# A change to a kernel

A Trainium2 kernel in Tile for eight cores. Each change is traced through the code before it is run; then its result is given, and at the end why.

## The inputs

From the reference program:

~~~python
kernel_name = 'mk_xattn_ffn_d1_seqx_r8_a8bc39'
~~~

The reference program's inputs, by name, type and shape, before any split over the cores:

~~~text
x: bfloat16 [8, 128, 256]
ctx_2048: bfloat16 [8, 128, 256]
L0_xattn_Wh: bfloat16 [2, 128, 128]
L0_xattn_wg_w: bfloat16 [256, 256]
L0_xattn_wo_w: bfloat16 [256, 256]
L0_xattn_gn_gamma: bfloat16 [256]
L0_xattn_gn_beta: bfloat16 [256]
L0_ffn_gate_w: bfloat16 [64, 256]
L0_ffn_w_gate_up: bfloat16 [64, 352, 256]
L0_ffn_w_down: bfloat16 [64, 256, 176]
L0_ffn_ws_gate_up: bfloat16 [704, 256]
L0_ffn_ws_down: bfloat16 [256, 352]
~~~

## The kernel

This version passes the check below.

~~~python
import numpy as np
import concourse.bass as bass
from concourse import mybir
BF = mybir.dt.bfloat16
F32 = mybir.dt.float32
ACTF = mybir.ActivationFunctionType
ALU = mybir.AluOpType
AX = mybir.AxisListType
CORES = ("core_a", "core_b", "hbm")
B, S, D, HD, H = 8, 128, 256, 128, 2
SL = 16
FF = 176
SLOTS = 32
def input_shard_spec():
    return {
        "x": (None, CORES, None),
        "L0_ffn_w_gate_up": (CORES, None, None),
        "L0_ffn_w_down": (CORES, None, None),
    }
def _mask_table():
    gam = 1.0 - 2.0 ** (-5.0 - np.arange(H, dtype=np.float64))
    idx = np.arange(S, dtype=np.float64)
    expo = idx[None, :] - idx[:, None]
    d = np.where(expo[None] <= 0, gam[:, None, None] ** expo[None], 0.0)
    dn = d / np.sqrt(d.sum(-1))[:, None, :] / np.sqrt(float(HD))
    m = dn.transpose(2, 0, 1)
    m = m.reshape(S, H, 8, SL).transpose(2, 0, 1, 3).reshape(8 * S, 1, H * SL)
    return np.concatenate([m, -m], axis=1).astype(np.float32)
ET = mybir.EngineType
def kernel(tc, ins, outs):
    nc = tc.nc
    with tc.sbuf_pool(name="sb", bufs=1) as sb, tc.psum_pool(name="ps", bufs=7) as ps, tc.psum_pool(name="psc", bufs=1) as psc:
        with tc.manual_schedule():
            _kernel(nc, tc, ins, outs, sb, ps, psc)
def _kernel(nc, tc, ins, outs, sb, ps, psc):
    out = outs[0]
    x_d, ctx_d = ins["x"], ins["ctx_2048"]
    wh_d, wg_d, wo_d = ins["L0_xattn_Wh"], ins["L0_xattn_wg_w"], ins["L0_xattn_wo_w"]
    gam_d, bet_d = ins["L0_xattn_gn_gamma"], ins["L0_xattn_gn_beta"]
    gate_d = ins["L0_ffn_gate_w"]
    wgu_d, wdn_d = ins["L0_ffn_w_gate_up"], ins["L0_ffn_w_down"]
    wsgu_d, wsdn_d = ins["L0_ffn_ws_gate_up"], ins["L0_ffn_ws_down"]
    mask_d = nc.inline_tensor(_mask_table(), name="decay_mask")
    V, A, P, SP = nc.vector, nc.scalar, nc.gpsimd, nc.sync
    mm = nc.tensor.matmul
    tp = nc.tensor.transpose
    def T(shape, dt, name):
        return sb.tile(shape, dt, name=name)
    def psf(name):
        return ps.tile([128, 512], F32, name=name, tag="bank")
    def psb(name):
        return ps.tile([128, 1024], BF, name=name, tag="bank")
    def cp(eng, dst, src):
        (A.copy if eng == "A" else V.tensor_copy)(dst, src)
    xall = T([128, 8, D], BF, "xall")
    rall = T([128, 8, 8], BF, "rall")
    z = T([128, 4, 2, 2, D], BF, "z")
    fin = T([128, B, D], BF, "fin")
    xs = T([128, D], BF, "xs")
    kn = T([128, B, D], BF, "kn")
    wh = T([128, H, HD], BF, "wh")
    wg = T([128, 2, D], BF, "wg")
    wo = T([128, 2, D], BF, "wo")
    gat2 = T([128, D], BF, "gat2")
    maskt = T([128, 2, H * SL], F32, "maskt")
    na = T([128, 8, D], BF, "na")
    nb = T([128, 8, D], BF, "nb")
    ncc = T([128, 8, D], BF, "ncc")
    dn = T([128, 8, 2, FF], BF, "dn")
    wsn = T([88, 8, D], BF, "wsn")
    wsd = T([128, 2, 352], BF, "wsd")
    gb = T([128, 2, 2], BF, "gb")
    ident = T([128, 128], BF, "ident")
    ones = T([128, 128], BF, "ones")
    A.dma_start(out=wh[:], in_=wh_d[:, :, :].rearrange("h d e -> d h e"))
    SP.dma_start(out=xs[:], in_=x_d[:, :, :].rearrange("b s d -> (b s) d"))
    A.dma_start(out=kn[:, 0:4], in_=ctx_d[0:4].rearrange("b t d -> t b d"))
    SP.dma_start(out=kn[:, 4:8], in_=ctx_d[4:8].rearrange("b t d -> t b d"))
    P.memset(ones[:], 1.0)
    P.affine_select(ident[:], ones[:], pattern=[[-1, 128]], compare_op=ALU.is_equal, fill=0.0, base=0, channel_multiplier=1)
    with nc.allow_non_contiguous_dma(reason="512 scalars"):
        P.dma_start(out=gb[:, 0], in_=gam_d[:].rearrange("(c p) -> p c", p=128))
        P.dma_start(out=gb[:, 1], in_=bet_d[:].rearrange("(c p) -> p c", p=128))
    P.memset(ncc[32:64], 0.0)
    pid = nc.sync.partition_id()
    SP.dma_start(out=wg[:], in_=wg_d[:, :].rearrange("(c p) n -> p c n", p=128))
    SP.dma_start(out=maskt[:], in_=mask_d[bass.ds(pid * 128, 128), :, :])
    SP.dma_start(out=wo[:], in_=wo_d[:, :].rearrange("(c p) n -> p c n", p=128))
    SP.dma_start(out=gat2[:], in_=gate_d[:, :].unsqueeze(0).to_broadcast([2, 64, D]))
    SP.dma_start(out=na[:], in_=wgu_d[:, 0:128, :].rearrange("e f h -> f e h"))
    SP.dma_start(out=nb[:], in_=wgu_d[:, FF:FF + 128, :].rearrange("e f h -> f e h"))
    SP.dma_start(out=wsn[:], in_=wsgu_d[:, :].rearrange("(c p) h -> p c h", p=88))
    SP.dma_start(out=ncc[0:48], in_=wgu_d[:, 128:FF, :].rearrange("e f h -> f e h"))
    SP.dma_start(out=ncc[64:112], in_=wgu_d[:, FF + 128:2 * FF, :].rearrange("e f h -> f e h"))
    SP.dma_start(out=dn[:], in_=wdn_d[:, :, :].rearrange("e (p t) f -> p e t f", t=2))
    SP.dma_start(out=wsd[:], in_=wsdn_d[:, :].rearrange("(p t) f -> p t f", t=2))
    lt = T([128, 128], BF, "lt")
    iot = T([128, SLOTS, 16], BF, "iot")
    zer = T([128, HD], BF, "zer")
    slot = T([128, 2], F32, "slot")
    sidx = T([128, 2], mybir.dt.int32, "sidx")
    vone = T([128, 1], BF, "vone")
    eps = T([128, 1], F32, "eps")
    dum = T([128, 1], F32, "dum")
    V.memset(vone[:], 1.0 / D)
    V.memset(eps[:], 1e-5)
    eps3 = T([128, 1], F32, "eps3")
    V.memset(eps3[:], 1e-3)
    V.memset(zer[:], 0.0)
    A.activation(dum[:], eps[:], ACTF.Sqrt)
    P.iota(sidx[:], pattern=[[0, 2]], base=0, channel_multiplier=1)
    P.iota(iot[:], pattern=[[1, SLOTS], [0, 16]], base=1, channel_multiplier=0, allow_small_or_imprecise_dtypes=True)
    P.affine_select(lt[:], ones[:], pattern=[[1, 128]], compare_op=ALU.is_gt, fill=0.0, base=0, channel_multiplier=-1)
    a1s = [T([112, 512], BF, f"a1_{q}") for q in range(4)]
    for q in range(2):
        P.memset(a1s[q][:], 0.0)
    gbf = T([128, 2], F32, "gbf")
    P.tensor_copy(gbf[:], gb[:, 0])
    cctx = tc.collective(replica_groups=[list(range(8))], shared_outs=[xall[:], rall[:], z[:], fin[:]], sems=9)
    cc = cctx.__enter__()
    pc = psc.tile([128, 512], F32, name="p_c")
    def warm(n):
        for _ in range(n):
            mm(pc[:, 0:128], ones[:], ones[:], start=True, stop=True)
    wgt = T([128, 8, 2, 384], BF, "wgt")
    wd0 = T([128, 8, D], BF, "wd0")
    wd1 = T([112, 8, D], BF, "wd1")
    wst = T([128, 2, 8, 88], BF, "wst")
    wsdt = T([88, 4, D], BF, "wsdt")
    def p_gu(src, n, lo, c, g):
        def go(eng):
            pp = psb(f"p_gu{lo}_{c}{g}")
            for i in range(4):
                tp(pp[:, i * n:(i + 1) * n], src[0:n, 4 * g + i, c * 128:(c + 1) * 128], ident[0:n, 0:n])
            cp(eng, wgt[:, 4 * g:4 * g + 4, c, lo:lo + n], pp[:, 0:4 * n].rearrange("p (e f) -> p e f", e=4))
        return go
    def p_dn(q, k):
        def go(eng):
            pp = psb(f"p_dn{q}{k}")
            lo, n, dst = (0, 128, wd0) if k == 0 else (64, 112, wd1)
            for i in range(4):
                tp(pp[0:n, i * 128:(i + 1) * 128], dn[:, 2 * q + i // 2, i % 2, lo:lo + n], ident[:])
            cp(eng, dst[:, 2 * q:2 * q + 2], pp[0:n, 0:512].rearrange("p (e f) -> p e f", e=2))
        return go
    def p_ws(c, g):
        def go(eng):
            pp = psb(f"p_ws{c}{g}")
            for i in range(4):
                tp(pp[:, i * 88:(i + 1) * 88], wsn[:, 4 * g + i, c * 128:(c + 1) * 128], ident[0:88, 0:88])
            cp(eng, wst[:, c, 4 * g:4 * g + 4], pp[:, 0:352].rearrange("p (i f) -> p i f", i=4))
        return go
    def p_wsd(g):
        def go(eng):
            pp = psb(f"p_wsd{g}")
            for i in range(4):
                tp(pp[0:88, i * 128:(i + 1) * 128], wsd[:, i % 2, (2 * g + i // 2) * 88:(2 * g + i // 2 + 1) * 88], ident[:])
            cp(eng, wsdt[:, 2 * g:2 * g + 2], pp[0:88, 0:512].rearrange("p (i f) -> p i f", i=2))
        return go
    prep = [p_gu(na, 128, 0, c, g) for g in range(2) for c in range(2)]
    prep += [p_gu(nb, 128, 128, c, g) for g in range(2) for c in range(2)]
    prep += [p_ws(c, g) for g in range(2) for c in range(2)]
    prep += [p_gu(ncc, 112, 256, c, g) for g in range(2) for c in range(2)]
    prep += [p_dn(q, k) for q in range(4) for k in range(2)]
    prep += [p_wsd(g) for g in range(2)]
    def fill(engs):
        for e in engs:
            if prep:
                prep.pop(0)(e)
    def rstd(dst, src, e):
        A.activation(dst, src, ACTF.Sqrt, bias=e[:], scale=1.0)
        V.reciprocal(dst, dst)
    def ksplit(q):
        pk = psb(f"p_kt{q}")
        for i in range(4):
            tp(pk[:, i * 128:(i + 1) * 128], kn[:, 2 * q + i // 2, (i % 2) * 128:(i % 2 + 1) * 128], ident[:])
        return pk
    kt = T([128, B, H, 128], BF, "kt")
    def kcopy(eng, q, pk):
        cp(eng, kt[:, 2 * q:2 * q + 2], pk[:, 0:512].rearrange("p (b h t) -> p b h t", b=2, h=2))
    warm(22)
    p0 = psb("p_wht")
    for h in range(H):
        tp(p0[:, h * 128:(h + 1) * 128], wh[:, h], ident[:])
    warm(5)
    wht = T([128, H, HD], BF, "wht")
    A.copy(wht[:], p0[:, 0:256].rearrange("p (h e) -> p h e", h=2))
    st = T([128, 6], F32, "ln1_st")
    V.bn_stats(st[:], xs[:])
    mv = T([128, 2], F32, "ln1_mv")
    V.bn_aggr(mv[:], st[:])
    r = T([128, 1], F32, "ln1_r")
    rstd(r[:], mv[:, 1:2], eps)
    xn = T([128, D], BF, "xn")
    V.tensor_scalar(xn[:], xs[:], mv[:, 0:1], r[:], op0=ALU.subtract, op1=ALU.mult)
    rs = T([128, H], F32, "rs")
    V.tensor_reduce(rs[:], wh[:], axis=AX.X, op=ALU.add)
    p2 = psb("p_xt")
    for h in range(H):
        tp(p2[:, h * 128:(h + 1) * 128], xn[:, h * 128:(h + 1) * 128], ident[:])
    p1 = psf("p_g")
    for h in range(H):
        mm(p1[:, h * 128:(h + 1) * 128], wht[:, h], wht[:, h], start=True, stop=True)
    xt = T([128, H, 128], BF, "xt")
    V.tensor_copy(xt[:], p2[:, 0:256].rearrange("p (h e) -> p h e", h=2))
    nrs = T([128, H], F32, "nrs")
    V.tensor_single_scalar(nrs[:], rs[:], -1.0 / D, op=ALU.mult)
    wc = T([128, H, D], BF, "wc")
    def wcen(h, g):
        V.tensor_scalar(wc[:, h, g * HD:(g + 1) * HD], wh[:, h] if g == h else zer[:], nrs[:, h:h + 1], None, op0=ALU.add)
    gm = T([128, H, HD], BF, "gm")
    A.copy(gm[:], p1[:, 0:256].rearrange("p (h e) -> p h e", h=2))
    pk0, pk1 = ksplit(0), ksplit(1)
    kcopy("A", 0, pk0)
    p3 = psf("p_u")
    for h in range(H):
        mm(p3[:, h * 128:(h + 1) * 128], gm[:, h], xt[:, h], start=True, stop=True)
    wcen(0, 0)
    kcopy("V", 1, pk1)
    pk2 = ksplit(2)
    u = T([128, H, 128], BF, "u")
    V.tensor_copy(u[:], p3[:, 0:256].rearrange("p (h e) -> p h e", h=2))
    pk3 = ksplit(3)
    kcopy("A", 2, pk2)
    kcopy("V", 3, pk3)
    p7 = psf("p_w")
    for n in range(2):
        for c in range(2):
            mm(p7[:, n * 128:(n + 1) * 128], wg[:, c, n * 128:(n + 1) * 128], xt[:, c], start=(c == 0), stop=(c == 1))
    p4 = psf("p_s")
    for h in range(H):
        for b in range(B):
            mm(p4[:, h * SL:(h + 1) * SL], kt[:, b, h], u[:, h, b * SL:(b + 1) * SL], start=(b == 0), stop=(b == B - 1))
    wcen(0, 1)
    am = T([128, 2, H * SL], F32, "am")
    V.tensor_tensor(am[:], p4[:, 0:H * SL].unsqueeze(1).to_broadcast([128, 2, H * SL]), maskt[:], op=ALU.mult)
    at = T([128, H * SL], BF, "at")
    V.scalar_tensor_tensor(at[:], am[:, 0], 1.0, am[:, 1], op0=ALU.max, op1=ALU.max)
    wr = T([128, 2, 128], BF, "wr")
    A.activation(wr[:], p7[:, 0:256].rearrange("p (n t) -> p n t", n=2), ACTF.Relu)
    wog = T([128, 2, D], BF, "wog")
    wob = T([128, 2, D], BF, "wob")
    for n in range(2):
        A.activation(wog[:, n], wo[:, n], ACTF.Copy, scale=gbf[:, n:n + 1])
    for n in range(2):
        P.tensor_scalar(wob[:, n], wo[:, n], gb[:, 1, n:n + 1], None, op0=ALU.mult)
    wcen(1, 0)
    wcen(1, 1)
    gsum = T([128, 1], F32, "gsum")
    V.tensor_reduce(gsum[:], gat2[:], axis=AX.X, op=ALU.add)
    gmean = T([128, 1], F32, "gmean")
    V.tensor_single_scalar(gmean[:], gsum[:], 1.0 / D, op=ALU.mult)
    gcen = T([128, D], F32, "gcen")
    P.tensor_scalar(gcen[:], gat2[:], gmean[:], None, op0=ALU.subtract)
    ghl = T([128, D], BF, "ghl")
    P.tensor_copy(ghl[:], gcen[:])
    P.tensor_tensor(ghl[64:128], gcen[64:128], ghl[64:128], op=ALU.subtract)
    p5 = psf("p_z")
    for h in range(H):
        for b in range(B):
            mm(p5[:, h * 128 + b * SL:h * 128 + (b + 1) * SL], kn[:, b, h * 128:(h + 1) * 128], at[:, h * SL:(h + 1) * SL], start=True, stop=True)
    zt = T([128, H, 128], BF, "zt")
    A.copy(zt[:, 1], p5[:, 128:256])
    V.tensor_copy(zt[:, 0], p5[:, 0:128])
    fill("A")
    p6 = psf("p_o")
    for n in range(2):
        for h in range(H):
            mm(p6[:, n * 128:(n + 1) * 128], wc[:, h, n * 128:(n + 1) * 128], zt[:, h], start=(h == 0), stop=(h == 1))
    p6v = p6[:, 0:256].rearrange("p (n t) -> p n t", n=2)
    pr = psf("p_wb")
    for c in range(2):
        mm(pr[:, 0:D], wr[:, c], wob[:, c], start=(c == 0), stop=(c == 1))
    fill("A")
    yt = T([128, 2, 128], BF, "yt")
    V.tensor_tensor(yt[:], p6v, wr[:], op=ALU.mult)
    sq = T([128, 2, 128], BF, "sq")
    A.activation(sq[:], p6v, ACTF.Square)
    xr = T([128, D], F32, "xr")
    V.tensor_tensor(xr[:], pr[:, 0:D], xs[:], op=ALU.add)
    pv = psf("p_var")
    for c in range(2):
        mm(pv[:, 0:1], sq[:, c], vone[:], start=(c == 0), stop=(c == 1))
    p8 = psf("p_wo")
    for c in range(2):
        mm(p8[:, 0:D], yt[:, c], wog[:, c], start=(c == 0), stop=(c == 1))
    ro = T([128, 1], F32, "gn_r")
    rstd(ro[:], pv[:, 0:1], eps3)
    fill("AA")
    x1 = T([128, D], BF, "x1")
    V.scalar_tensor_tensor(x1[:], p8[:, 0:D], ro[:], xr[:], op0=ALU.mult, op1=ALU.add)
    pg = psb("p_gt")
    for c in range(2):
        tp(pg[:, c * 128:(c + 1) * 128], ghl[:, c * 128:(c + 1) * 128], ident[:])
    px = psb("p_x1t")
    for c in range(2):
        tp(px[:, c * 128:(c + 1) * 128], x1[:, c * 128:(c + 1) * 128], ident[:])
    gt = T([128, 2, 2, 64], BF, "gt")
    A.copy(gt[:], pg[:, 0:256].rearrange("p (c k e) -> p c k e", c=2, k=2))
    x1t = T([128, 2, 128], BF, "x1t")
    A.copy(x1t[:], px[:, 0:256].rearrange("p (c t) -> p c t", c=2))
    st2 = T([128, 6], F32, "ln2_st")
    V.bn_stats(st2[:], x1[:])
    mv2 = T([128, 2], F32, "ln2_mv")
    V.bn_aggr(mv2[:], st2[:])
    r2 = T([128, 1], F32, "ln2_r")
    rstd(r2[:], mv2[:, 1:2], eps)
    x2 = T([128, D], BF, "x2")
    V.tensor_scalar(x2[:], x1[:], mv2[:, 0:1], r2[:], op0=ALU.subtract, op1=ALU.mult)
    inc = cc.remote_dma_broadcast_einops(xall[:], x2[:], remote_sem=cc.sems[0], repeat="R p f -> S p R f")
    cc.wait_inc(cc.sems[0], inc, acquire=[xall[:]])
    fill("A")
    pl = psf("p_lg")
    for c in range(2):
        for k in range(2):
            mm(pl[:, 0:64], x1t[:, c], gt[:, c, k], start=(c == 0 and k == 0), stop=(c == 1 and k == 1))
    lg = pl[:, 0:64]
    m8 = T([128, 8], F32, "m8")
    V.max(out=m8[:], in_=lg)
    msk = T([128, 64], BF, "msk")
    V.tensor_scalar(msk[:], lg, m8[:, 5:6], None, op0=ALU.is_ge)
    fill("A")
    prk = psf("p_rk")
    mm(prk[:, 0:64], lt[:], msk[:], start=True, stop=True)
    nm = T([128, 1], F32, "nm")
    V.scalar_tensor_tensor(nm[:], m8[:, 0:1], -1.0, r2[:], op0=ALU.mult, op1=ALU.mult)
    r1 = T([128, 64], BF, "r1")
    V.scalar_tensor_tensor(r1[:], prk[:, 0:64], 1.0, msk[:], op0=ALU.add, op1=ALU.mult)
    inc = cc.remote_dma_broadcast_einops(rall[:], r1[:], remote_sem=cc.sems[1], rearrange="R p (S e) -> S p R e")
    cc.wait_inc(cc.sems[1], inc, acquire=[rall[:]])
    r1e = T([128, 8, 8, 16], BF, "r1e")
    wre = T([128, 8, 8, 16], BF, "wre")
    for q in range(2, 4):
        P.memset(a1s[q][:], 0.0)
    P.tensor_copy(r1e[:], r1[:].rearrange("p (r e) -> p e r", r=8).unsqueeze(3).to_broadcast([128, 8, 8, 16]))
    ex = T([128, 64], F32, "ex")
    esum = T([128, 1], F32, "esum")
    A.activation(ex[:], lg, ACTF.Exp, bias=nm[:], scale=r2[:], accum_out=esum[:])
    dum2 = T([128, 1], F32, "dum2")
    A.activation(dum2[:], esum[:], ACTF.Silu)
    pz = psb("p_x2t")
    for c in range(2):
        tp(pz[:, c * 128:(c + 1) * 128], x2[:, c * 128:(c + 1) * 128], ident[:])
    x2t = T([128, 2, 128], BF, "x2t")
    V.tensor_copy(x2t[:], pz[:, 0:256].rearrange("p (c t) -> p c t", c=2))
    fill("VV")
    exm = T([128, 64], F32, "exm")
    s6 = T([128, 1], F32, "s6")
    V.scalar_tensor_tensor(exm[:], ex[:], 1.0, msk[:], op0=ALU.mult, op1=ALU.mult, accum_out=s6[:])
    den = T([128, 1], F32, "den")
    V.scalar_tensor_tensor(den[:], esum[:], 1e-20, s6[:], op0=ALU.mult, op1=ALU.add)
    rden = T([128, 1], F32, "rden")
    V.reciprocal(rden[:], den[:])
    wts = T([128, 8, 8], BF, "wts")
    V.tensor_scalar(wts[:].rearrange("p e r -> p r e"), exm[:].rearrange("p (r e) -> p r e", r=8), rden[:], None, op0=ALU.mult)
    P.tensor_copy(wre[:], wts[:].unsqueeze(3).to_broadcast([128, 8, 8, 16]))
    V.tensor_single_scalar(sidx[:], sidx[:], 15, op=ALU.bitwise_and)
    V.tensor_single_scalar(slot[:, 0:1], sidx[:, 0:1], 1.0, op=ALU.add)
    V.tensor_single_scalar(slot[:, 1:2], sidx[:, 1:2], 17.0, op=ALU.add)
    fill("AV" * 6)
    pd = T([128, 4, SLOTS, 8, 2], BF, "pd")
    xd = T([128, 2, 4, 8, 2, 2, 16], BF, "xd")
    y = T([128, 4, 2, 2, D], BF, "y")
    acts = {}
    def onehot(q):
        V.tensor_tensor(pd[:, q], rall[:, :, 2 * q:2 * q + 2].unsqueeze(1).to_broadcast([128, SLOTS, 8, 2]),
                        iot[:].rearrange("p j (s e) -> p j s e", e=2), op=ALU.is_equal)
    def dispatch(q, engs):
        for c in range(2):
            pq = psf(f"p_xd{q}{c}")
            for s in range(8):
                mm(pq[:, s * 64:(s + 1) * 64], xall[:, s, c * 128:(c + 1) * 128], pd[:, q, :, s].rearrange("p j e -> p e j"), start=True, stop=True)
            cp(engs[c], xd[:, c, q].rearrange("p s e h j -> p (s e h j)"), pq[:])
    def gateup(q):
        g0, tl, u0 = psf(f"p_g0{q}"), psf(f"p_tl{q}"), psf(f"p_u0{q}")
        for dst, lo, n in ((g0, 0, 128), (tl, 256, 112), (u0, 128, 128)):
            for k in range(2):
                for c in range(2):
                    mm(dst[0:n, k * 256:(k + 1) * 256], wgt[:, 2 * q + k, c, lo:lo + n],
                       xd[:, c, q, :, k].rearrange("p s h j -> p h s j"), start=(c == 0), stop=(c == 1))
        s0 = T([128, 512], BF, f"s0_{q}")
        s1 = T([48, 512], BF, f"s1_{q}")
        a0 = T([128, 512], BF, f"a0_{q}")
        a1 = a1s[q]
        A.activation(s0[:], g0[:], ACTF.Silu)
        A.activation(s1[:], tl[0:48, :], ACTF.Silu)
        V.tensor_tensor(a1[64:112, :], tl[64:112, :], s1[:], op=ALU.mult)
        V.tensor_tensor(a0[:], u0[:], s0[:], op=ALU.mult)
        acts[q] = (a0, a1)
    def send(q, k0, k1, sem):
        inc = cc.remote_dma_broadcast_einops(z[:, q, k0:k1].rearrange("p k h d -> p (k h d)"), y[:, q, k0:k1].rearrange("p k h d -> p (k h d)"),
                                             remote_sem=sem, rearrange="R (S p) f -> S (R p) f")
        cc.wait_inc(sem, inc, acquire=[z[:, q, k0:k1]])
    def down(q, last=False):
        a0, a1 = acts[q]
        for k in range(2):
            e = 2 * q + k
            py = psf(f"p_y{e}")
            for hf in range(2):
                cols = slice(k * 256 + hf * 128, k * 256 + (hf + 1) * 128)
                mm(py[:, hf * 256:(hf + 1) * 256], a0[:, cols], wd0[:, e], start=True, stop=False)
                mm(py[:, hf * 256:(hf + 1) * 256], a1[:, cols], wd1[:, e], start=False, stop=True)
            if last:
                A.copy(y[:, q, k, 0], py[:, 0:256])
                V.tensor_copy(y[:, q, k, 1], py[:, 256:512])
                send(q, k, k + 1, cc.sems[2 + q + k])
            else:
                cp("V" if k == 0 else "A", y[:, q, k], py[:].rearrange("p (h d) -> p h d", h=2))
        if not last:
            send(q, 0, 2, cc.sems[2 + q])
    pwt = T([128, 8, 2, 128], BF, "pwt")
    def combine(q, last):
        for k in range(2):
            for hf in range(2):
                mm(pc[:, 0:D], pwt[:, 2 * q + k, hf], z[:, q, k, hf], start=False, stop=(last and k == 1 and hf == 1))
    sg, su = psf("p_sg"), psf("p_su")
    for dst, o in ((sg, 0), (su, 4)):
        for i in range(4):
            for c in range(2):
                mm(dst[0:88, i * 128:(i + 1) * 128], wst[:, c, o + i], x2t[:, c], start=(c == 0), stop=(c == 1))
    ssil = T([88, 4, 128], BF, "ssil")
    A.activation(ssil[:], sg[0:88, :].rearrange("p (i t) -> p i t", i=4), ACTF.Silu)
    sact = T([88, 4, 128], BF, "sact")
    V.tensor_tensor(sact[:], su[0:88, :].rearrange("p (i t) -> p i t", i=4), ssil[:], op=ALU.mult)
    pr1, pwv = psb("p_r1t"), psb("p_wtt")
    for e in range(8):
        tp(pr1[:, e * 128:(e + 1) * 128], r1e[:, e].rearrange("p r j -> p (r j)"), ident[:])
    r1t = T([128, 8, 128], BF, "r1t")
    wtt = T([128, 8, 128], BF, "wtt")
    po = T([128, 2, 8, 128], BF, "po")
    onehot(0)
    dispatch(0, "AV")
    for q in range(1, 4):
        onehot(q)
    dispatch(1, "AV")
    V.tensor_copy(r1t[:], pr1[:].rearrange("p (e t) -> p e t", e=8))
    gateup(0)
    for e in range(8):
        tp(pwv[:, e * 128:(e + 1) * 128], wre[:, e].rearrange("p r j -> p (r j)"), ident[:])
    A.copy(wtt[:], pwv[:].rearrange("p (e t) -> p e t", e=8))
    for hf in range(2):
        V.tensor_scalar(po[:, hf], r1t[:], slot[:, hf:hf + 1], None, op0=ALU.is_equal)
        P.tensor_tensor(pwt[:, :, hf], po[:, hf], wtt[:], op=ALU.mult)
    fill("AVAVAV")
    gateup(1)
    dispatch(2, "AA")
    fill("VVVV")
    for i in range(4):
        mm(pc[:, 0:D], sact[:, i], wsdt[:, i], start=(i == 0), stop=False)
    down(0)
    gateup(2)
    dispatch(3, "AA")
    down(1)
    gateup(3)
    down(2)
    down(3, True)
    for q in range(4):
        combine(q, q == 3)
    fo = T([128, D], BF, "fo")
    V.tensor_tensor(fo[:].rearrange("p (k t) -> p t k", t=2), pc[:, 0:D].rearrange("p (t k) -> p t k", t=2),
                    x1[:].rearrange("p (k t) -> p t k", t=2), op=ALU.add)
    for h in range(2):
        inc = cc.remote_dma_broadcast_einops(fin[:, 4 * h:4 * h + 4], fo[64 * h:64 * h + 64], remote_sem=cc.sems[7 + h],
                                             repeat="R (b s) f -> S (R s) b f", sizes={"s": SL})
        cc.wait_inc(cc.sems[7 + h], inc, acquire=[fin[:, 4 * h:4 * h + 4]])
    cctx.__exit__(None, None, None)
    for h in range(2):
        (SP, A)[h].dma_start(out=out[4 * h:4 * h + 4].rearrange("b p d -> p b d"), in_=fin[:, 4 * h:4 * h + 4])
~~~

## The check

Each version is built for the chip and then run in the instruction-level simulator with its race detector on. The run must end, and the outputs must be finite and agree with the reference within bounds. A version can fail by a data race, a semaphore race, a deadlock, NaN or inf, wrong values, a read of memory that it has not written, or a refusal by the build. The simulator fills memory that was never written with NaN and refuses most reads of bytes that still belong to an earlier tile. Tile gives a tile its slot at its first write; tiles of one tag take their slots in the order in which the code first writes them, while other ready work may be reordered; a deadlock over slots is found when the kernel is built. The race detector takes semaphore waits and drains, with what follows from them, as order. Queue order serves between TensorE's matmuls and transposes, except in the row-tile case below; on another engine it does not order a compute instruction's write after an earlier compute instruction's read, whatever the distance. It also counts as data races, when nothing orders them, two engines on one PSUM bank and 32-partition quadrant, reads included; two matmuls from different row tiles of one tiling mode into one bank and quadrant; and two Pool instructions in which different Q7 cores both read or both write the same 16 partitions, the cores being counted from each operand's start partition. A wait on an engine's compute instruction covers its earlier compute instructions. Most reads of SBUF or PSUM bytes last written under another tensor's name are refused, padding included.

## Change 1, to the kernel above

~~~diff
--- before.py
+++ after.py
@@ -76,12 +76,12 @@
     SP.dma_start(out=xs[:], in_=x_d[:, :, :].rearrange("b s d -> (b s) d"))
     A.dma_start(out=kn[:, 0:4], in_=ctx_d[0:4].rearrange("b t d -> t b d"))
     SP.dma_start(out=kn[:, 4:8], in_=ctx_d[4:8].rearrange("b t d -> t b d"))
-    P.memset(ones[:], 1.0)
+    V.memset(ones[:], 1.0)
     P.affine_select(ident[:], ones[:], pattern=[[-1, 128]], compare_op=ALU.is_equal, fill=0.0, base=0, channel_multiplier=1)
     with nc.allow_non_contiguous_dma(reason="512 scalars"):
         P.dma_start(out=gb[:, 0], in_=gam_d[:].rearrange("(c p) -> p c", p=128))
         P.dma_start(out=gb[:, 1], in_=bet_d[:].rearrange("(c p) -> p c", p=128))
-    P.memset(ncc[32:64], 0.0)
+    V.memset(ncc[32:64], 0.0)
     pid = nc.sync.partition_id()
     SP.dma_start(out=wg[:], in_=wg_d[:, :].rearrange("(c p) n -> p c n", p=128))
     SP.dma_start(out=maskt[:], in_=mask_d[bass.ds(pid * 128, 128), :, :])
@@ -103,19 +103,18 @@
     eps = T([128, 1], F32, "eps")
     dum = T([128, 1], F32, "dum")
     V.memset(vone[:], 1.0 / D)
+    eps3 = T([128, 1], F32, "eps3")
+    mhalf = T([128, 1], F32, "mhalf")
+    ebase = T([128, 64], F32, "ebase")
     V.memset(eps[:], 1e-5)
-    eps3 = T([128, 1], F32, "eps3")
     V.memset(eps3[:], 1e-3)
+    V.memset(mhalf[:], -0.5)
+    V.memset(ebase[:], float(np.e))
     V.memset(zer[:], 0.0)
-    A.activation(dum[:], eps[:], ACTF.Sqrt)
+    A.activation(dum[:], eps[:], ACTF.Silu)
     P.iota(sidx[:], pattern=[[0, 2]], base=0, channel_multiplier=1)
-    P.iota(iot[:], pattern=[[1, SLOTS], [0, 16]], base=1, channel_multiplier=0, allow_small_or_imprecise_dtypes=True)
-    P.affine_select(lt[:], ones[:], pattern=[[1, 128]], compare_op=ALU.is_gt, fill=0.0, base=0, channel_multiplier=-1)
     a1s = [T([112, 512], BF, f"a1_{q}") for q in range(4)]
-    for q in range(2):
-        P.memset(a1s[q][:], 0.0)
     gbf = T([128, 2], F32, "gbf")
-    P.tensor_copy(gbf[:], gb[:, 0])
     cctx = tc.collective(replica_groups=[list(range(8))], shared_outs=[xall[:], rall[:], z[:], fin[:]], sems=9)
     cc = cctx.__enter__()
     pc = psc.tile([128, 512], F32, name="p_c")
@@ -156,19 +155,25 @@
                 tp(pp[0:88, i * 128:(i + 1) * 128], wsd[:, i % 2, (2 * g + i // 2) * 88:(2 * g + i // 2 + 1) * 88], ident[:])
             cp(eng, wsdt[:, 2 * g:2 * g + 2], pp[0:88, 0:512].rearrange("p (i f) -> p i f", i=2))
         return go
-    prep = [p_gu(na, 128, 0, c, g) for g in range(2) for c in range(2)]
-    prep += [p_gu(nb, 128, 128, c, g) for g in range(2) for c in range(2)]
+    prep = [p_gu(na, 128, 0, c, 0) for c in range(2)]
+    prep += [p_gu(nb, 128, 128, c, 0) for c in range(2)]
+    prep += [p_gu(na, 128, 0, c, 1) for c in range(2)]
+    prep += [p_gu(ncc, 112, 256, c, 0) for c in range(2)]
     prep += [p_ws(c, g) for g in range(2) for c in range(2)]
-    prep += [p_gu(ncc, 112, 256, c, g) for g in range(2) for c in range(2)]
-    prep += [p_dn(q, k) for q in range(4) for k in range(2)]
+    prep += [p_dn(0, k) for k in range(2)]
+    prep += [p_gu(nb, 128, 128, c, 1) for c in range(2)]
+    prep += [p_gu(ncc, 112, 256, c, 1) for c in range(2)]
     prep += [p_wsd(g) for g in range(2)]
+    prep += [p_dn(q, k) for q in range(1, 4) for k in range(2)]
     def fill(engs):
         for e in engs:
             if prep:
                 prep.pop(0)(e)
-    def rstd(dst, src, e):
-        A.activation(dst, src, ACTF.Sqrt, bias=e[:], scale=1.0)
-        V.reciprocal(dst, dst)
+    def rstd(name, src, e):
+        t = T([128, 1], F32, name)
+        P.tensor_tensor(t[:], src, e[:], op=ALU.add)
+        P.tensor_tensor(t[:], t[:], mhalf[:], op=ALU.pow)
+        return t
     def ksplit(q):
         pk = psb(f"p_kt{q}")
         for i in range(4):
@@ -177,45 +182,47 @@
     kt = T([128, B, H, 128], BF, "kt")
     def kcopy(eng, q, pk):
         cp(eng, kt[:, 2 * q:2 * q + 2], pk[:, 0:512].rearrange("p (b h t) -> p b h t", b=2, h=2))
-    warm(22)
+    warm(26)
     p0 = psb("p_wht")
     for h in range(H):
         tp(p0[:, h * 128:(h + 1) * 128], wh[:, h], ident[:])
-    warm(5)
+    warm(4)
     wht = T([128, H, HD], BF, "wht")
     A.copy(wht[:], p0[:, 0:256].rearrange("p (h e) -> p h e", h=2))
     st = T([128, 6], F32, "ln1_st")
     V.bn_stats(st[:], xs[:])
     mv = T([128, 2], F32, "ln1_mv")
     V.bn_aggr(mv[:], st[:])
-    r = T([128, 1], F32, "ln1_r")
-    rstd(r[:], mv[:, 1:2], eps)
+    r = rstd("ln1_r", mv[:, 1:2], eps)
+    P.iota(iot[:], pattern=[[1, SLOTS], [0, 16]], base=1, channel_multiplier=0, allow_small_or_imprecise_dtypes=True)
+    rs = T([128, H], F32, "rs")
+    V.tensor_reduce(rs[:], wh[:], axis=AX.X, op=ALU.add)
     xn = T([128, D], BF, "xn")
     V.tensor_scalar(xn[:], xs[:], mv[:, 0:1], r[:], op0=ALU.subtract, op1=ALU.mult)
-    rs = T([128, H], F32, "rs")
-    V.tensor_reduce(rs[:], wh[:], axis=AX.X, op=ALU.add)
+    nrs = T([128, H], F32, "nrs")
+    V.tensor_single_scalar(nrs[:], rs[:], -1.0 / D, op=ALU.mult)
+    p1 = psf("p_g")
+    for h in range(H):
+        mm(p1[:, h * 128:(h + 1) * 128], wht[:, h], wht[:, h], start=True, stop=True)
     p2 = psb("p_xt")
     for h in range(H):
         tp(p2[:, h * 128:(h + 1) * 128], xn[:, h * 128:(h + 1) * 128], ident[:])
-    p1 = psf("p_g")
-    for h in range(H):
-        mm(p1[:, h * 128:(h + 1) * 128], wht[:, h], wht[:, h], start=True, stop=True)
     xt = T([128, H, 128], BF, "xt")
     V.tensor_copy(xt[:], p2[:, 0:256].rearrange("p (h e) -> p h e", h=2))
-    nrs = T([128, H], F32, "nrs")
-    V.tensor_single_scalar(nrs[:], rs[:], -1.0 / D, op=ALU.mult)
     wc = T([128, H, D], BF, "wc")
-    def wcen(h, g):
-        V.tensor_scalar(wc[:, h, g * HD:(g + 1) * HD], wh[:, h] if g == h else zer[:], nrs[:, h:h + 1], None, op0=ALU.add)
+    def wcen(eng, h, g):
+        eng.tensor_scalar(wc[:, h, g * HD:(g + 1) * HD], wh[:, h] if g == h else zer[:], nrs[:, h:h + 1], None, op0=ALU.add)
+    wcen(P, 0, 0)
+    wcen(P, 0, 1)
+    P.tensor_copy(gbf[:], gb[:, 0])
     gm = T([128, H, HD], BF, "gm")
     A.copy(gm[:], p1[:, 0:256].rearrange("p (h e) -> p h e", h=2))
     pk0, pk1 = ksplit(0), ksplit(1)
     kcopy("A", 0, pk0)
+    kcopy("V", 1, pk1)
     p3 = psf("p_u")
     for h in range(H):
         mm(p3[:, h * 128:(h + 1) * 128], gm[:, h], xt[:, h], start=True, stop=True)
-    wcen(0, 0)
-    kcopy("V", 1, pk1)
     pk2 = ksplit(2)
     u = T([128, H, 128], BF, "u")
     V.tensor_copy(u[:], p3[:, 0:256].rearrange("p (h e) -> p h e", h=2))
@@ -226,11 +233,13 @@
     for n in range(2):
         for c in range(2):
             mm(p7[:, n * 128:(n + 1) * 128], wg[:, c, n * 128:(n + 1) * 128], xt[:, c], start=(c == 0), stop=(c == 1))
+    warm(3)
     p4 = psf("p_s")
     for h in range(H):
         for b in range(B):
             mm(p4[:, h * SL:(h + 1) * SL], kt[:, b, h], u[:, h, b * SL:(b + 1) * SL], start=(b == 0), stop=(b == B - 1))
-    wcen(0, 1)
+    warm(5)
+    wcen(V, 1, 0)
     am = T([128, 2, H * SL], F32, "am")
     V.tensor_tensor(am[:], p4[:, 0:H * SL].unsqueeze(1).to_broadcast([128, 2, H * SL]), maskt[:], op=ALU.mult)
     at = T([128, H * SL], BF, "at")
@@ -243,17 +252,9 @@
         A.activation(wog[:, n], wo[:, n], ACTF.Copy, scale=gbf[:, n:n + 1])
     for n in range(2):
         P.tensor_scalar(wob[:, n], wo[:, n], gb[:, 1, n:n + 1], None, op0=ALU.mult)
-    wcen(1, 0)
-    wcen(1, 1)
+    wcen(V, 1, 1)
     gsum = T([128, 1], F32, "gsum")
     V.tensor_reduce(gsum[:], gat2[:], axis=AX.X, op=ALU.add)
-    gmean = T([128, 1], F32, "gmean")
-    V.tensor_single_scalar(gmean[:], gsum[:], 1.0 / D, op=ALU.mult)
-    gcen = T([128, D], F32, "gcen")
-    P.tensor_scalar(gcen[:], gat2[:], gmean[:], None, op0=ALU.subtract)
-    ghl = T([128, D], BF, "ghl")
-    P.tensor_copy(ghl[:], gcen[:])
-    P.tensor_tensor(ghl[64:128], gcen[64:128], ghl[64:128], op=ALU.subtract)
     p5 = psf("p_z")
     for h in range(H):
         for b in range(B):
@@ -261,88 +262,93 @@
     zt = T([128, H, 128], BF, "zt")
     A.copy(zt[:, 1], p5[:, 128:256])
     V.tensor_copy(zt[:, 0], p5[:, 0:128])
+    gmean = T([128, 1], F32, "gmean")
+    V.tensor_single_scalar(gmean[:], gsum[:], 1.0 / D, op=ALU.mult)
+    gcen = T([128, D], F32, "gcen")
+    V.tensor_scalar(gcen[:], gat2[:], gmean[:], None, op0=ALU.subtract)
+    ghl = T([128, D], BF, "ghl")
+    P.tensor_copy(ghl[:], gcen[:])
+    P.tensor_tensor(ghl[64:128], gcen[64:128], ghl[64:128], op=ALU.subtract)
     fill("A")
     p6 = psf("p_o")
     for n in range(2):
         for h in range(H):
             mm(p6[:, n * 128:(n + 1) * 128], wc[:, h, n * 128:(n + 1) * 128], zt[:, h], start=(h == 0), stop=(h == 1))
     p6v = p6[:, 0:256].rearrange("p (n t) -> p n t", n=2)
-    pr = psf("p_wb")
-    for c in range(2):
-        mm(pr[:, 0:D], wr[:, c], wob[:, c], start=(c == 0), stop=(c == 1))
-    fill("A")
     yt = T([128, 2, 128], BF, "yt")
     V.tensor_tensor(yt[:], p6v, wr[:], op=ALU.mult)
     sq = T([128, 2, 128], BF, "sq")
     A.activation(sq[:], p6v, ACTF.Square)
+    pr = psf("p_wb")
+    for c in range(2):
+        mm(pr[:, 0:D], wr[:, c], wob[:, c], start=(c == 0), stop=(c == 1))
+    fill("A")
     xr = T([128, D], F32, "xr")
     V.tensor_tensor(xr[:], pr[:, 0:D], xs[:], op=ALU.add)
+    p8 = psf("p_wo")
+    for c in range(2):
+        mm(p8[:, 0:D], yt[:, c], wog[:, c], start=(c == 0), stop=(c == 1))
     pv = psf("p_var")
     for c in range(2):
         mm(pv[:, 0:1], sq[:, c], vone[:], start=(c == 0), stop=(c == 1))
-    p8 = psf("p_wo")
-    for c in range(2):
-        mm(p8[:, 0:D], yt[:, c], wog[:, c], start=(c == 0), stop=(c == 1))
-    ro = T([128, 1], F32, "gn_r")
-    rstd(ro[:], pv[:, 0:1], eps3)
-    fill("AA")
+    vo = T([128, 1], F32, "gn_v")
+    V.tensor_copy(vo[:], pv[:, 0:1])
+    ro = rstd("gn_r", vo[:], eps3)
+    pg = psb("p_gt")
+    for c in range(2):
+        tp(pg[:, c * 128:(c + 1) * 128], ghl[:, c * 128:(c + 1) * 128], ident[:])
+    gt = T([128, 2, 2, 64], BF, "gt")
+    A.copy(gt[:], pg[:, 0:256].rearrange("p (c k e) -> p c k e", c=2, k=2))
+    fill("A")
     x1 = T([128, D], BF, "x1")
     V.scalar_tensor_tensor(x1[:], p8[:, 0:D], ro[:], xr[:], op0=ALU.mult, op1=ALU.add)
-    pg = psb("p_gt")
-    for c in range(2):
-        tp(pg[:, c * 128:(c + 1) * 128], ghl[:, c * 128:(c + 1) * 128], ident[:])
     px = psb("p_x1t")
     for c in range(2):
         tp(px[:, c * 128:(c + 1) * 128], x1[:, c * 128:(c + 1) * 128], ident[:])
-    gt = T([128, 2, 2, 64], BF, "gt")
-    A.copy(gt[:], pg[:, 0:256].rearrange("p (c k e) -> p c k e", c=2, k=2))
+    fill("A")
     x1t = T([128, 2, 128], BF, "x1t")
-    A.copy(x1t[:], px[:, 0:256].rearrange("p (c t) -> p c t", c=2))
+    V.tensor_copy(x1t[:], px[:, 0:256].rearrange("p (c t) -> p c t", c=2))
     st2 = T([128, 6], F32, "ln2_st")
     V.bn_stats(st2[:], x1[:])
     mv2 = T([128, 2], F32, "ln2_mv")
     V.bn_aggr(mv2[:], st2[:])
-    r2 = T([128, 1], F32, "ln2_r")
-    rstd(r2[:], mv2[:, 1:2], eps)
+    r2 = rstd("ln2_r", mv2[:, 1:2], eps)
+    P.affine_select(lt[:], ones[:], pattern=[[1, 128]], compare_op=ALU.is_gt, fill=0.0, base=0, channel_multiplier=-1)
     x2 = T([128, D], BF, "x2")
     V.tensor_scalar(x2[:], x1[:], mv2[:, 0:1], r2[:], op0=ALU.subtract, op1=ALU.mult)
     inc = cc.remote_dma_broadcast_einops(xall[:], x2[:], remote_sem=cc.sems[0], repeat="R p f -> S p R f")
     cc.wait_inc(cc.sems[0], inc, acquire=[xall[:]])
-    fill("A")
     pl = psf("p_lg")
     for c in range(2):
         for k in range(2):
             mm(pl[:, 0:64], x1t[:, c], gt[:, c, k], start=(c == 0 and k == 0), stop=(c == 1 and k == 1))
+    fill("AA")
     lg = pl[:, 0:64]
     m8 = T([128, 8], F32, "m8")
     V.max(out=m8[:], in_=lg)
     msk = T([128, 64], BF, "msk")
     V.tensor_scalar(msk[:], lg, m8[:, 5:6], None, op0=ALU.is_ge)
-    fill("A")
     prk = psf("p_rk")
     mm(prk[:, 0:64], lt[:], msk[:], start=True, stop=True)
-    nm = T([128, 1], F32, "nm")
-    V.scalar_tensor_tensor(nm[:], m8[:, 0:1], -1.0, r2[:], op0=ALU.mult, op1=ALU.mult)
+    eln = T([128, 64], F32, "eln")
+    V.tensor_scalar(eln[:], lg, m8[:, 0:1], r2[:], op0=ALU.subtract, op1=ALU.mult)
     r1 = T([128, 64], BF, "r1")
     V.scalar_tensor_tensor(r1[:], prk[:, 0:64], 1.0, msk[:], op0=ALU.add, op1=ALU.mult)
     inc = cc.remote_dma_broadcast_einops(rall[:], r1[:], remote_sem=cc.sems[1], rearrange="R p (S e) -> S p R e")
     cc.wait_inc(cc.sems[1], inc, acquire=[rall[:]])
+    ex = T([128, 64], F32, "ex")
+    P.tensor_tensor(ex[:], ebase[:], eln[:], op=ALU.pow)
+    pz = psb("p_x2t")
+    for c in range(2):
+        tp(pz[:, c * 128:(c + 1) * 128], x2[:, c * 128:(c + 1) * 128], ident[:])
     r1e = T([128, 8, 8, 16], BF, "r1e")
     wre = T([128, 8, 8, 16], BF, "wre")
-    for q in range(2, 4):
-        P.memset(a1s[q][:], 0.0)
     P.tensor_copy(r1e[:], r1[:].rearrange("p (r e) -> p e r", r=8).unsqueeze(3).to_broadcast([128, 8, 8, 16]))
-    ex = T([128, 64], F32, "ex")
-    esum = T([128, 1], F32, "esum")
-    A.activation(ex[:], lg, ACTF.Exp, bias=nm[:], scale=r2[:], accum_out=esum[:])
-    dum2 = T([128, 1], F32, "dum2")
-    A.activation(dum2[:], esum[:], ACTF.Silu)
-    pz = psb("p_x2t")
-    for c in range(2):
-        tp(pz[:, c * 128:(c + 1) * 128], x2[:, c * 128:(c + 1) * 128], ident[:])
     x2t = T([128, 2, 128], BF, "x2t")
     V.tensor_copy(x2t[:], pz[:, 0:256].rearrange("p (c t) -> p c t", c=2))
-    fill("VV")
+    fill("VAV")
+    esum = T([128, 1], F32, "esum")
+    V.tensor_reduce(esum[:], ex[:], axis=AX.X, op=ALU.add)
     exm = T([128, 64], F32, "exm")
     s6 = T([128, 1], F32, "s6")
     V.scalar_tensor_tensor(exm[:], ex[:], 1.0, msk[:], op0=ALU.mult, op1=ALU.mult, accum_out=s6[:])
@@ -353,10 +359,12 @@
     wts = T([128, 8, 8], BF, "wts")
     V.tensor_scalar(wts[:].rearrange("p e r -> p r e"), exm[:].rearrange("p (r e) -> p r e", r=8), rden[:], None, op0=ALU.mult)
     P.tensor_copy(wre[:], wts[:].unsqueeze(3).to_broadcast([128, 8, 8, 16]))
+    for q in range(4):
+        P.memset(a1s[q][:], 0.0)
     V.tensor_single_scalar(sidx[:], sidx[:], 15, op=ALU.bitwise_and)
     V.tensor_single_scalar(slot[:, 0:1], sidx[:, 0:1], 1.0, op=ALU.add)
     V.tensor_single_scalar(slot[:, 1:2], sidx[:, 1:2], 17.0, op=ALU.add)
-    fill("AV" * 6)
+    fill("AVAVA")
     pd = T([128, 4, SLOTS, 8, 2], BF, "pd")
     xd = T([128, 2, 4, 8, 2, 2, 16], BF, "xd")
     y = T([128, 4, 2, 2, D], BF, "y")
~~~

### Trace

1. The hunks, in order.
- `ones` and `ncc[32:64]` memsets move from Pool to Vector.
- New tiles `mhalf` [128,1] and `ebase` [128,64]. The dummy activation becomes Silu. `iota(iot)`, `affine_select(lt)`, the `a1s` memsets and the `gbf` copy leave the preamble.
- `prep` is reordered. `rstd` becomes two Pool `tensor_tensor` instructions (add, pow) and returns its tile.
- `warm` counts change to 26 and 4. `p_g` now precedes `p_xt` on tag `bank`. `wcen` takes an engine.
- `warm(3)` and `warm(5)` are added around `p_s`, on `pc`.
- The `gcen` subtraction moves to Vector, after `zt`.
- `p_wb`, `p_wo`, `p_var` and `p_gt` are reordered. New `vo` copies `pv` to SBUF. `x1t` is copied by Vector.
- The Exp activation gives way to `eln` (Vector), `ex` (Pool pow) and `esum` (Vector reduce). `nm` and `dum2` go.
- All four `a1s` memsets come after `wre`. Several `fill` strings change.

2. Preamble moves: is every moved producer still ahead of its reader? `V.memset(ones[:], 1.0)` stands before the `affine_select` of `ident` and before `warm`. `ncc[32:64]` is zeroed before the DMA into `ncc[0:48]`, and rows 48 to 63 keep the zeros that a 112-row transpose reads. `iot` is written after the first `rstd`, while its first reader is `onehot(0)`. `lt` is written before `mm(prk[:, 0:64], lt[:], ...)`. `gbf` is copied before the `wog` activations. Each closes on the code's order, with semaphores supplied by Tile.

3. `rstd` on Pool: may an operand be in PSUM? The first call reads `mv[:, 1:2]`, the third `mv2[:, 1:2]`, both SBUF. The second would have read `pv`, which Pool cannot reach under the Trainium skill's page "PSUM — Partial Sum Buffer". The code inserts `V.tensor_copy(vo[:], pv[:, 0:1])` and passes `vo`, so this closes. The in-place pow reads `t` and `mhalf`; `mhalf` is set by `V.memset(mhalf[:], -0.5)`. Both Pool instructions start at partition 0, so each core meets its own partitions. Whether `ALU.pow` is accepted for a Pool `tensor_tensor` the Trainium skill does not say; this stays as residual doubt.

4. Softmax: is `ex` the same value? `eln = (lg - m8[0]) * r2`, and `ex = e ** eln`. The old form was `exp(r2*lg - m8[0]*r2)`, equal to it. `eln` is at most 0, so nothing overflows. The Vector instruction takes one PSUM tensor, `lg`, with SBUF scalars. `esum` is a free-axis sum of `ex`, replacing `accum_out`. The values agree.

5. PSUM slots, seven in tag `bank`. Early order: `p_wht`, `p_g`, `p_xt`, `p_kt0`, `p_kt1`, `p_u`, `p_kt2`, then `p_kt3`. The eighth needs the release of `p_wht`, whose reader `A.copy(wht...)` is earlier in the code. Later, `p_wo` is live across `p_var`, `p_gt` and one fill tile until `x1`: far below seven. `p_lg` is live across two fill tiles and `p_rk`, its last reader being `eln`. No cycle shows. `warm(3)` and `warm(5)` write `pc[:, 0:128]`, which nobody reads then; the real group begins with `start=(i == 0)` over all 256 columns, so nothing stale is summed.

6. `a1s`: the memsets of all four follow `wre`. `gateup(0)` writes `a1[64:112]` after that, and `down` reads all 112 rows with 0 to 63 zero. Closed by `for q in range(4): P.memset(a1s[q][:], 0.0)`.

7. The `prep` list: does every entry still run? Length before: 4+4+4+4+8+2 = 26. Length after:
- na group 0: positions 1–2
- nb group 0: 3–4
- na group 1: 5–6
- ncc group 0: 7–8
- ws: 9–12
- dn(0): 13–14
- nb group 1: 15–16
- ncc group 1: 17–18
- wsd: 19–20
- dn(1): 21–22
- dn(2): 23–24
- dn(3): 25–26

So 26 again.

8. How many pops? The old strings gave 1+1+2+1+1+2+12+6+4 = 30, and the guard `if prep:` absorbed the surplus of 4. In the new code:
- `fill("A")` after `ghl`: total 1
- `fill("A")` after `p_wb`: 2
- `fill("A")` after `gt`: 3
- `fill("A")` after `p_x1t`: 4
- `fill("AA")` after `p_lg`: 6
- `fill("VAV")` after `x2t`: 9
- `fill("AVAVA")` after `slot`: 14
- unchanged `fill("AVAVAV")`: 20
- unchanged `fill("VVVV")`: 24

The removed calls are the one after the `xall` wait, the one after `msk`, and the `fill("AA")` after the old `rstd`. No further call stands after `fill("VVVV")`. 24 pops serve 26 entries.

9. Do the earlier consumers still get their data? `p_s*` weights at 9–12 are done by the 14th pop, before `sg`/`su`. `gateup(0)` needs 1–4 and 7–8, done. `gateup(1)` covers experts 2 and 3, still group 0. `gateup(2)` and `gateup(3)` need 5–6 and 15–18, done by 20. `wsdt` at 19–20 is done before the `sact` matmuls. `down(0)` to `down(2)` need 13–14 and 21–24, done.

10. What about entries 25 and 26? `p_dn(3, 0)` is the only writer of `wd0[:, 6:8]` and `p_dn(3, 1)` of `wd1[:, 6:8]`, through `cp(eng, dst[:, 2 * q:2 * q + 2], ...)`. Neither closure runs. `down(3, True)` has k=0, e=6: `mm(py[:, hf * 256:(hf + 1) * 256], a0[:, cols], wd0[:, e], start=True, stop=False)` reads `wd0[:, 6]`. No memset or DMA writes `wd0` or `wd1`. The pool has `bufs=1` and each tile its own name, so no other write fills those bytes. The read meets never-written memory, NaN in the simulator.

11. Weighing. The shortfall in step 10 is certain on every schedule, since the list is popped while the kernel is built. The pow operand is only an open doubt. No race or deadlock was found. The forecast is a read of unwritten memory at `down(3)`, with the NaN reaching the output as its consequence if the read itself is let through.

Verdict before the run: it reads memory that it has not written, or goes out of bounds (chance of passing: 4 in 100).

### Result

The version read memory that it had not written, or went out of bounds.

~~~text
concourse.bass_interp.WorkerFailure: Worker process crashed during simulation: 1 (exit code 1), 2 (exit code 1), 3 (exit code 1), 4 (exit code 1), 5 (exit code 1), 6 (exit code 1), 7 (exit code 1), 8 (exit code 1)
Worker 1 raised RuntimeError: Attempt to read data for sbuf tensor wd0_176 (id: 43) accessed memory that's uninitialized
(The other workers' errors are in this exception's `raised`, and on stderr.)
~~~

## Trying a fix

Step 10 found this fault: `wd0_176` in the message is the tile `wd0`, whose columns 6 and 7 lack `p_dn(3, 0)`, while 24 pops serve 26 entries. A repair must supply two more pops before `down(3, True)`; the last `fill` does so and keeps the new order.

~~~diff
--- before.py
+++ after.py
@@ -452,5 +452,5 @@
     gateup(1)
     dispatch(2, "AA")
-    fill("VVVV")
+    fill("VVVVVV")
     for i in range(4):
         mm(pc[:, 0:D], sact[:, i], wsdt[:, i], start=(i == 0), stop=False)
~~~

The total becomes 20 + 6 = 26, so entries 25 and 26 write `wd0[:, 6:8]` and `wd1[:, 6:8]` before any `down` call. Both new `bank` tiles are read by Vector at once, when no other bank tile has a reader still to come, so seven slots suffice. The remaining risk is that the stopped run hid a race, or a wrong value from `ALU.pow` on Pool. That doubt is modest beside the certain cure. Chance of passing: 90 in 100.

The patched version passed the check.

The run confirms that 26 pops for 26 entries cure the fault; the patched version was not run on a chip. `fill("VVVVVV")` gives up nothing that the change set out to do. It places both late transposes and copies before the `sact` matmuls, although only `down(3, True)` needs them. `if prep:` still hides a surplus, and no line shows that `prep` ends empty.

## Why change 1 failed

`prep` is a Python list emptied while the kernel is built, and a closure that is never popped emits no instruction. The rule against reading unwritten bytes is the check's. Before the change the strings held 30 letters, and `if prep:` absorbed the surplus of 4. On a chip nothing would load those weights either, so experts 6 and 7 would multiply leftover bytes (not run).

The trace in hindsight. Steps 7, 8 and 10 decided it, and they hold: the entries, the pops and the two closures left over agree with a recount.

Step 3's doubt about `ALU.pow` on Pool is settled for the build and the simulator: the failing version was built and ran to the `wd0` read, and the patched version keeps those lines and passes. What a chip does with it was not run. Steps 5 and 6 found no slot cycle and no `a1s` gap; the patched version, with those lines unchanged, bears that out.

To carry over. When a change moves or shortens calls that pop build-time work from a list behind a guard like `if prep:`, recount pops against entries, and name which buffers the last entries write and who reads them.
